# A change to a kernel

A Trainium2 kernel in raw Bass. Each change is traced through the code before it is run; then its result is given, and at the end why.

## The inputs

The reference program's inputs, by name, type and shape:

~~~text
x: float32 [1250, 1024]
src: int32 [40000]
dst: int32 [40000]
L0_gnn_W1: float32 [1024, 1024]
L0_gnn_b1: float32 [1024]
L0_gnn_gamma: float32 [1024]
L0_gnn_beta: float32 [1024]
L0_gnn_W2: float32 [1024, 1024]
L0_gnn_b2: float32 [1024]
L0_mix_Wq: float32 [1024, 1024]
L0_mix_Wk: float32 [1024, 1024]
L0_mix_Wv: float32 [1024, 1024]
L0_mix_proj: float32 [64, 256]
L0_mix_Wo: float32 [1024, 1024]
L0_mix_bo: float32 [1024]
L0_ffn_Wr: float32 [8, 1024]
L0_ffn_W1: float32 [8, 512, 1024]
L0_ffn_W2: float32 [8, 1024, 256]
~~~

## The kernel

This version passes the check below. Parts that the changes do not touch are left out, as marked.

~~~python
from contextlib import ExitStack
import numpy as np
import concourse.bass as bass
from concourse import mybir
F32 = mybir.dt.float32
F32R = mybir.dt.float32r
BF16 = mybir.dt.bfloat16
F16 = mybir.dt.float16
I32 = mybir.dt.int32
ALU = mybir.AluOpType
ACT = mybir.ActivationFunctionType
AX = mybir.AxisListType
N, D = 1250, 1024
T = 125
NT = N // T
KD = D // 128
CW = 418
NP = 3 * CW
NE = 40000
CH = 125
NCH = NE // CH
GC = 4
NG = NCH // GC
HEADS, DH, FEAT = 16, 64, 256
PAIRS = HEADS // 2
EXP, FF = 8, 256
BN_EPS, LN_EPS, ATT_EPS = 1e-5, 1e-5, 1e-8
COMBOS = ((0, 0), (0, 1), (1, 0))
def slab_steps():
    s = [("H", 1, f) for f in range(KD)] + [("H", 2, f) for f in range(KD)]
    s += [("V", 0), ("K", 0), ("Q", 0)]
    for p in range(1, PAIRS):
        s += [("K", p), ("Q", p), ("V", p)]
    s += [("O", f) for f in range(KD)]
    for e in range(EXP):
        s += [("GA", e, 0), ("VA", e, 0), ("GA", e, 1), ("VA", e, 1)]
    return s
SLABS = slab_steps()
SLAB = {k: n for n, k in enumerate(SLABS)}
def steps():
# ... lines 41 to 51 left out
    def with_split(key):
        n = SLAB[key] + 1
        return ([("P", n)] if n < len(SLABS) else []) + [key]
# ... lines 55 to 65 left out
                o.append(("HT", f - 1))
        if layer == 1:
            o.append(("HT", KD - 1))
    o += [("XT", i) for i in range(NT)]
    o += with_split(("V", 0)) + with_split(("K", 0)) + [("VT", 0)] + with_split(("Q", 0))
    for p in range(PAIRS):
        more = p + 1 < PAIRS
        o += [("KK", p, 0)]
        for i in range(1, NT):
            o += [("KK", p, i), ("KV", p, i - 1)]
        o += [("KV", p, NT - 1), ("QP", p, 0, 0), ("S", p), ("QP", p, 0, 1)]
        o += with_split(("K", p + 1)) if more else []
        o += [("AT", p, 0), ("QP", p, 1, 0), ("QP", p, 1, 1)]
        o += with_split(("Q", p + 1)) if more else []
# ... lines 80 to 88 left out
        if j + 1 < NT:
            o.append(("FL", j + 1))
        o.append(("FT", j))
    o += [("R",), ("W2P", 0)]
    for e in range(EXP):
        o += with_split(("GA", e, 0))
        if e:
# ... lines 96 to 99 left out
    return o
ORDER = steps()
PSUM_KINDS = {"G", "GT", "DB", "Z", "H", "HT", "XT", "V", "VT", "K", "Q", "KK", "QP", "AT",
              "O", "OT", "FT", "R", "GA", "VA", "OUT"}
ACT_KINDS = PSUM_KINDS - {"O", "OT", "OUT"} | {"P", "ZP", "S", "AP", "W2P", "LNB"}
DVE_KINDS = {"ZP", "Z", "P", "XT", "VT", "K", "Q", "KK", "S", "QP", "RC", "AP", "O", "OT",
             "FL", "FT", "R", "W2P", "VA", "OUT"}
def numbered(kinds):
    return {k: n + 1 for n, k in enumerate(k for k in ORDER if k[0] in kinds)}
FULL = numbered(PSUM_KINDS)
ACTED = numbered(ACT_KINDS)
DVED = numbered(DVE_KINDS)
def slot_of(key):
    return (FULL[key] - 1) % 2
def freed(key):
    return (FULL[key] - 1) // 2 + 1
def build(nc, x, src_cols, dst_cols, dst_groups, slabs, w2, wr, proj, feat_rows, consts, group_no, tie,
          iota, pe, out):
    ctx = ExitStack()
    with ctx:
        sem = lambda name: ctx.enter_context(nc.semaphore(name))
        small = lambda name, shape, dt=F32: ctx.enter_context(nc.sbuf_tensor(name, shape, dt))
        ident = small("ident", [128, 128])
        onesf = small("onesf", [128, 128])
        ones_r = small("ones_r", [128, 64], F32R)
        zeros = small("zeros", [128, 128], BF16)
        eps = small("eps", [128, 1])
        rows = small("rows", [128, 5 * KD])
        b1c, gammac, betac, b2c, boc = (rows[:, KD * i:KD * i + KD] for i in range(5))
        proj_p = [small(f"proj_{n}", [128, FEAT], F32R) for n in ("hi", "lo")]
        wr_p = [small(f"wr_{n}", [128, KD * EXP], F32R) for n in ("hi", "lo")]
        gno = small("gno", [NG, 2])
        tile_no = small("tile_no", [NG, 2 * NT])
        gmm = small("gmm", [NG, 2])
# ... lines 134 to 153 left out
        def at(name, off, shape, dt=F32):
            return nc.alloc_sbuf_tensor_at(name, shape, dt, offset=base + off)
        BIG = 2 * KD * NP * 4
        big = [at("big_hi", 0, [128, KD, NP], F32R), at("big_lo", BIG // 2, [128, KD, NP], F32R)]
        slab_raw = [at(f"slab_raw{s}", BIG + 4096 * s, [128, KD * 128]) for s in range(2)]
        slab_p = [[at(f"slab_{'hl'[q]}{s}", BIG + 8192 + 8192 * s + 4096 * q, [128, KD, 128], F32R)
                   for q in range(2)] for s in range(2)]
        R = BIG + 24576
        proj_raw = at("proj_raw", BIG + 8192 + 12288, [128, FEAT])
        wr_raw = at("wr_raw", BIG + 8192 + 12288 + 1024, [128, KD * EXP])
        dx = at("dx", 0, [T, NT, D])
        xt = [at(f"xt{s}", 40960 + 4096 * s, [T, D]) for s in range(2)]
        xn = [at(f"xn{s}", 49152 + 4096 * s, [T, D]) for s in range(2)]
# ... lines 167 to 176 left out
        XS = R + 50176
# ... lines 178 to 182 left out
        ZT = XS + 30720
# ... lines 184 to 189 left out
        q_p = [at(f"qT_{'hl'[q]}", R + 5024 * q, [128, NP], F32R) for q in range(2)]
        k_p = [at(f"kT_{'hl'[q]}", R + 10048 + 5024 * q, [128, NP], F32R) for q in range(2)]
        vt = at("vT", R + 20096, [128, NP])
        v_p = [at(f"v_{'hl'[q]}", R + 25120 + 5120 * q, [T, NT, 128], F32R) for q in range(2)]
        qp_p = [at(f"qp_{'hl'[q]}", R + 35360 + 10048 * q, [128, 2, NP], F32R) for q in range(2)]
        xn_in = [at(f"xn_in{s}", R + 35360 + 4096 * s, [T, D]) for s in range(2)]
        kk_p = [[at(f"kk_{'hl'[q]}{s}", R + 55456 + 4096 * s + 2048 * q, [T, 2, FEAT], F32R)
                 for q in range(2)] for s in range(2)]
        s_p = [at(f"s_{'hl'[q]}", R + 63648 + 2048 * q, [128, 2, 2, 128], F32R) for q in range(2)]
        num = at("num", R + 67744, [128, NP])
        nrm = at("nrm", R + 72768, [128, NP])
        att = at("att", R + 77792, [128, NP])
        acc = at("acc", R, [T, NT, D])
        gnn_in = [at(f"gnn_in{s}", R + 40960 + 5024 * s, [128, NP]) for s in range(2)]
        otmp = [at(f"otmp{s}", R + 51008 + 5024 * s, [128, NP]) for s in range(2)]
# ... lines 205 to 210 left out
        w2_raw = at("w2_raw", R + 71104, [128, 2, D])
        w2_p = [at(f"w2_{'hl'[q]}", R + 79296 + 8192 * q, [128, 2, D], F32R) for q in range(2)]
        lg = at("lg", R + 61056, [T, NT, EXP])
        cmp_gt = at("cmp_gt", R + 61376, [T, NT, EXP * EXP])
        cmp_ge = at("cmp_ge", R + 66080, [T, NT, EXP * EXP])
        tie_t = at("tie_t", R + 95680, [T, EXP * EXP])
        rank = at("rank", R + 95936, [T, NT, EXP])
        rsm = at("rsm", R + 96256, [T, 8 * NT])
        rtmp = at("rtmp", R + 96576, [T, NT, EXP])
        slot = [ctx.enter_context(nc.psum_tensor(f"slot{s}", [128, 1536], F32)) for s in range(2)]
        kvb = [ctx.enter_context(nc.psum_tensor(f"kvb{s}", [128, 512], F32)) for s in range(2)]
        xn_d = nc.dram_tensor("xn_d", [N, D], F32, kind="Internal").ap()
        xs_d = [nc.dram_tensor(f"xs_d{i}", [KD, T, NT * 128], F32, kind="Internal").ap() for i in range(2)]
        gnn_d = nc.dram_tensor("gnn_d", [KD, 128, NP], F32, kind="Internal").ap()
        at_d = nc.dram_tensor("at_d", [KD, 128, NP], F32, kind="Internal").ap()
        const_in = sem("const_in")
# ... lines 227 to 256 left out
        gnn_stored = [sem(f"gnn_stored{s}") for s in range(2)]
        xn_landed = [sem(f"xn_landed{s}") for s in range(2)]
        kv_full = sem("kv_full")
# ... lines 260 to 267 left out
        w2_landed = sem("w2_landed")
        act_made = sem("act_made")
        out_stored = sem("out_stored")
        psum_full = sem("psum_full")
        slot_free = [sem(f"slot_free{s}") for s in range(2)]
        act_done = sem("act_done")
        dve_done = sem("dve_done")
        proj_hi = sem("proj_hi")
        proj_lo = sem("proj_lo")
        def chunks(ap):
            return ap.rearrange("p (q c) -> p q c", c=CW)
        def cols(ps, rows_=128):
            return ps[:rows_, :].rearrange("p (q c) -> p q c", c=512)[:, :, :CW]
        def blocks(ps, n, w, rows_):
            return ps[:rows_, :n * 128].rearrange("p (j c) -> p j c", c=128)[:, :, :w]
        block = ctx.enter_context(nc.Block())
        @block.sync
        def _(sp):
            sp.dma_start(dsti[:, :], dst_cols).then_inc(edges_in, 16)
# ... lines 287 to 290 left out
            sp.dma_start(tile_no[:, :], group_no[:, 2:2 + 2 * NT]).then_inc(edges_in, 16)
            sp.dma_start(ident[:, :], consts).then_inc(const_in, 16)
            sp.dma_start(rows[:, :], feat_rows).then_inc(const_in, 16)
            sp.dma_start(proj_raw[0:DH, :], proj).then_inc(const_in, 16)
            sp.dma_start(proj_raw[DH:128, :], proj).then_inc(const_in, 16)
            sp.dma_start(wr_raw[:, :], wr).then_inc(const_in, 16)
            for n in range(2):
                sp.dma_start(slab_raw[n][:, :], slabs[n]).then_inc(slab_landed[n], 16)
            def load_xs(layer, t):
                s = t % 2
                if layer == 1 and t == 0:
                    for r in range(2):
                        sp.wait_ge(x0_stored[r], 16 * NT // 2)
                if layer == 2 and t == 0:
                    sp.wait_ge(h_stored, 16 * KD)
                sp.dma_start(xs_raw[s][:, :, :].rearrange("p j c -> p (j c)"),
                             xs_d[layer - 1][t]).then_inc(xs_landed[s], 16)
            for k in ORDER:
# ... lines 309 to 354 left out
                        sp.wait_ge(psum_full, FULL[k])
                        sp.dma_start(xn_in[i % 2][:, :], xn_d[T * (i + 2):T * (i + 3), :]
                                     ).then_inc(xn_landed[i % 2], 16)
                elif k[0] == "RC":
                    p = k[1]
                    sp.wait_ge(dve_done, DVED[k])
                    sp.dma_start(at_d[p], att[:, :]).then_inc(att_stored, 16)
# ... lines 362 to 402 left out
        def _(pool):
            pool.memset(zeros[:, :], 0.0).then_inc(memset_done, 1)
            pool.memset(onesf[:, :], 1.0).then_inc(memset_done, 1)
            pool.memset(eps[:, :], LN_EPS).then_inc(memset_done, 1)
            pool.memset(adj[:, :, N:NP].bitcast(F32), 0.0).then_inc(memset_done, 1)
            pool.memset(dinv_b[:, N:NP], 0.0).then_inc(memset_done, 1)
            pool.wait_ge(keys_ready, 1)
            pool.partition_all_reduce(key_m[:, :], key_b[:, :], NG, bass.bass_isa.ReduceOp.max
                                      ).then_inc(keys_max, 1)
            for k in ORDER:
                if k[0] == "G":
                    b = k[1]
                    if b == 0:
                        pool.wait_ge(const_in, 16 * 5)
                    pool.wait_ge(act_done, ACTED[k])
                    blk = cnt[b % 2][:, T * b:T * b + T]
                    pool.tensor_tensor(blk, blk, ident[:T, :T], ALU.add).then_inc(diag_added, 1)
                elif k[0] == "LNB":
                    i = k[1]
                    pool.wait_ge(act_done, ACTED[k])
                    pool.wait_ge(pe_landed[i % 2], 16 * (i // 2 + 1))
                    if i >= 2:
                        pool.wait_ge(x0_stored[i % 2], 16 * (i // 2))
                    pool.tensor_tensor(x0t[i % 2][:, :], xn[i % 2][:, :], pet[i % 2][:, :], ALU.add
                                       ).then_inc(x0_ready, 1)
        @block.scalar
        def _(act):
            links = [0]
            def link(ins):
                links[0] += 1
                ins.then_inc(achain, 1)
                act.wait_ge(achain, links[0])
            def done(k, ins, free=True):
                ins.then_inc(act_done, 1)
            copy = lambda o, i, **kw: act.activation(o, i, ACT.Copy, **kw)
            for k in ORDER:
# ... lines 439 to 477 left out
                elif kind == "DEG":
                    act.wait_ge(dinv_ready, 1)
                    act.activation(std[:T, :], nw[:T, 0:NT], ACT.Sqrt).then_inc(deg_sqrt, 1)
                    act.wait_ge(const_in, 16 * 5)
                    copy(proj_p[0][:, :], proj_raw[:, :]).then_inc(proj_hi, 1)
                    copy(wr_p[0][:, :], wr_raw[:, :]).then_inc(proj_hi, 1)
                elif kind == "DB":
                    copy(dinv_b[:, 0:N].rearrange("p (j c) -> p j c", c=T), blocks(ps, NT, T, 128)
                         ).then_inc(act_done, 1)
# ... lines 487 to 496 left out
                elif kind == "P":
                    n = k[1]
                    if n == 0:
                        act.wait_ge(proj_lo, 1)
                    act.wait_ge(slab_landed[n % 2], 16 * (n // 2 + 1))
                    if n >= 2:
                        act.wait_ge(psum_full, FULL[SLABS[n - 2]])
# ... lines 504 to 528 left out
                elif kind == "V":
                    copy(chunks(vt[:, :]), cols(ps)).then_inc(act_done, 1)
                elif kind == "VT":
                    copy(v_p[0][:, :, :].rearrange("p j c -> p (j c)"), ps[:T, :NT * 128]).then_inc(act_done, 1)
                elif kind in ("K", "Q"):
                    copy(chunks((k_p if kind == "K" else q_p)[0][:, :]), cols(ps)).then_inc(act_done, 1)
                elif kind == "KK":
                    act.activation(kk_p[k[2] % 2][0][:, :, :],
                                   ps[:T, :1024].rearrange("p (h c) -> p h c", c=512)[:, :, :FEAT], ACT.Relu
                                   ).then_inc(act_done, 1)
                elif kind == "S":
                    act.wait_ge(kv_full, k[1] + 1)
                    copy(s_p[0][:, :, :, :].rearrange("p h f c -> p (h f c)"), kvb[k[1] % 2][:, :]
                         ).then_inc(act_done, 1)
                elif kind == "QP":
                    act.activation(chunks(qp_p[0][:, k[3], :]), cols(ps), ACT.Relu).then_inc(act_done, 1)
                elif kind == "AT":
# ... lines 546 to 560 left out
                    act.wait_ge(ln2_var, 1)
                    act.activation(std[:T, :], l2mv[:, 1:2 * NT:2], ACT.Sqrt, bias=eps[:T, :]).then_inc(ln2_std, 1)
                elif kind == "R":
                    copy(lg[:, :, :].rearrange("p j e -> p (j e)"), ps[:T, :NT * EXP]).then_inc(act_done, 1)
                    act.wait_ge(exp_in, 1)
                    act.activation(rsm[:, 3 * NT:4 * NT], rsm[:, 2 * NT:3 * NT], ACT.Exp).then_inc(exp_out, 1)
                elif kind == "W2P":
# ... lines 568 to 572 left out
                elif kind == "GA":
                    e, t = k[1], k[2]
                    if e == 0 and t == 0:
                        act.wait_ge(dve_done, DVED[("R",)])
                    elif 2 * e + t:
                        act.wait_ge(act_made, 2 * e + t)
                    act.activation(chunks(sil[:, :]), cols(ps), ACT.Silu).then_inc(act_done, 1)
# ... lines 580 to 584 left out
        def _(dve):
            links = [0]
            def link(ins):
                links[0] += 1
                ins.then_inc(chain, 1)
                dve.wait_ge(chain, links[0])
            def tt(o, a, b, op):
                return dve.tensor_tensor(o, a, b, op)
            def ts(o, a, s1, op0, s2=None, op1=None):
                return dve.tensor_scalar(o, a, s1, s2, op0, op1) if op1 is not None else \
                    dve.tensor_scalar(o, a, s1, None, op0)
            def newton(res, v, root, n, rows_, tmp):
                a, b = tmp[:rows_, 0:n], tmp[:rows_, n:2 * n]
                link(dve.reciprocal(a, root))
                link(tt(b, a, a, ALU.mult))
                link(tt(b, b, v, ALU.mult))
                link(ts(b, b, -0.5, ALU.mult, 1.5, ALU.add))
                return tt(res, a, b, ALU.mult)
# ... lines 603 to 634 left out
            for k in ORDER:
# ... lines 636 to 660 left out
                elif kind == "DEG":
# ... lines 662 to 665 left out
                    link(newton(dinv[:, :], nw[:T, 0:NT], std[:T, :], NT, T, nw[:, NT:3 * NT]))
                    tt(diag[:, :, :], ident[:T, :T].unsqueeze(1).to_broadcast([T, NT, T]),
                       dinv[:, :].unsqueeze(2).to_broadcast([T, NT, T]), ALU.mult).then_inc(diag_ready, 1)
                    dve.wait_ge(proj_hi, 2)
                    tt(proj_p[1][:, :], proj_raw[:, :], proj_p[0][:, :].bitcast(F32), ALU.subtract)
                    tt(wr_p[1][:, :], wr_raw[:, :], wr_p[0][:, :].bitcast(F32), ALU.subtract)
                    dve.memset(ones_r[:, :].bitcast(F32), 1.0).then_inc(proj_lo, 1)
                elif kind == "ZP":
                    _, layer, t = k
                    s_, n = t % 2, (layer - 1) * KD + t
# ... lines 676 to 717 left out
                       big[0][:, :, T * i:T * i + T].bitcast(F32), ALU.subtract).then_inc(dve_done, 1)
                elif kind == "VT":
                    dve.wait_ge(act_done, ACTED[k])
                    tt(v_p[1][:, :, :].rearrange("p j c -> p (j c)"), ps[:T, :NT * 128],
                       v_p[0][:, :, :].bitcast(F32).rearrange("p j c -> p (j c)"), ALU.subtract
                       ).then_inc(dve_done, 1)
                elif kind in ("K", "Q"):
                    parts = k_p if kind == "K" else q_p
# ... lines 726 to 728 left out
                elif kind == "KK":
                    dve.wait_ge(act_done, ACTED[k])
                    dve.scalar_tensor_tensor(
                        out=kk_p[k[2] % 2][1][:, :, :],
                        in0=ps[:T, :1024].rearrange("p (h c) -> p h c", c=512)[:, :, :FEAT], scalar=0.0,
                        in1=kk_p[k[2] % 2][0][:, :, :].bitcast(F32), op0=ALU.max, op1=ALU.subtract
                    ).then_inc(dve_done, 1)
                elif kind == "S":
                    dve.wait_ge(act_done, ACTED[k])
                    tt(s_p[1][:, :, :, :].rearrange("p h f c -> p (h f c)"), kvb[k[1] % 2][:, :],
                       s_p[0][:, :, :, :].bitcast(F32).rearrange("p h f c -> p (h f c)"), ALU.subtract
                       ).then_inc(dve_done, 1)
                elif kind == "QP":
                    dve.wait_ge(act_done, ACTED[k])
                    dve.scalar_tensor_tensor(
# ... lines 744 to 784 left out
                        dve.wait_ge(psum_full, FULL[("FT", j - 2)])
                    ts(flat[j % 2][:, :], acc[:, j, :], l2mv[:, 2 * j:2 * j + 1], ALU.subtract,
                       rstd[:, j:j + 1], ALU.mult).then_inc(dve_done, 1)
                elif kind == "R":
                    dve.wait_ge(act_done, ACTED[k])
                    dve.wait_ge(const_in, 16 * 6)
                    l_, rk, rt = lg[:, :, :], rank[:, :, :], rtmp[:, :, :]
                    sh = [T, NT, EXP, EXP]
                    g4 = cmp_gt[:, :, :].rearrange("p j (e o) -> p j e o", o=EXP)
                    h4 = cmp_ge[:, :, :].rearrange("p j (e o) -> p j e o", o=EXP)
                    me, other = l_.unsqueeze(3).to_broadcast(sh), l_.unsqueeze(2).to_broadcast(sh)
# ... lines 796 to 830 left out
                elif kind == "OUT":
                    e, j = k[1], k[2]
                    dve.wait_ge(psum_full, u)
                    if e:
                        dve.wait_ge(dve_done, DVED[("OUT", e - 1, j)])
                    else:
                        dve.wait_ge(dve_done, DVED[("R",)])
                    dve.scalar_tensor_tensor(out=acc[:, j, :], in0=ps[:T, :D],
                                             scalar=rw[:, j * EXP + e:j * EXP + e + 1],
                                             in1=acc[:, j, :], op0=ALU.mult, op1=ALU.add).then_inc(dve_done, 1)
        @block.tensor
        def _(ten):
# ... lines 843 to 869 left out
            for k in ORDER:
# ... lines 871 to 917 left out
                elif kind in ("H", "V", "K", "Q", "O", "GA", "VA"):
                    if kind == "H" and k[2] == 0:
                        ten.wait_ge(dve_done, DVED[("Z", k[1], KD - 1)])
                    if kind == "V" and k[1] == 0:
                        ten.wait_ge(dve_done, DVED[("XT", NT - 1)])
                    if kind == "GA" and k[1] == 0 and k[2] == 0:
                        ten.wait_ge(dve_done, DVED[("FT", NT - 1)])
# ... lines 925 to 948 left out
                elif kind == "KK":
                    p, i = k[1], k[2]
                    if i == 0:
                        ten.wait_ge(dve_done, DVED[("K", p)])
                    if p == 0 and i == 0:
                        ten.wait_ge(proj_lo, 1)
                    for c, (a, b) in enumerate(COMBOS):
                        for h in range(2):
                            mm = ten.matmul(ps[:T, 512 * h:512 * h + FEAT],
                                            k_p[a][64 * h:64 * h + 64, T * i:T * i + T],
                                            proj_p[b][64 * h:64 * h + 64, :], start=(c == 0), stop=(c == 2))
                elif kind == "KV":
                    p, i = k[1], k[2]
                    ten.wait_ge(dve_done, DVED[("KK", p, i)])
                    if i == 0:
                        ten.wait_ge(dve_done, DVED[("VT", p)])
                        if p >= 2:
                            ten.wait_ge(dve_done, DVED[("S", p - 2)])
                    bank = kvb[p % 2]
                    for h in range(2):
                        for f in range(2):
                            o = 256 * h + 128 * f
                            ov, on = (o, o + 64) if h == 0 else (o + 64, o)
                            first = i == 0 and h == 0 and f == 0
                            for a, b in COMBOS:
                                w = kk_p[i % 2][a][:, h, 128 * f:128 * f + 128]
                                ten.matmul(bank[:, ov:ov + 64], w, v_p[b][:, i, 64 * h:64 * h + 64],
                                           start=(first and (a, b) == (0, 0)), stop=(i == NT - 1),
                                           skip_group_check=True)
                                if (a, b) != (0, 1):
                                    mm = ten.matmul(bank[:, on:on + 64], w, ones_r[:T, :],
                                                    start=False, stop=(i == NT - 1), skip_group_check=True)
                    if i == NT - 1:
                        mm.then_inc(kv_full, 1)
                    continue
                elif kind == "QP":
                    p, h, f = k[1:]
                    if h == 0 and f == 0:
                        ten.wait_ge(dve_done, DVED[("Q", p)])
                    for c, (a, b) in enumerate(COMBOS):
                        for q in range(3):
                            mm = ten.matmul(ps[:, 512 * q:512 * q + CW],
                                            proj_p[a][64 * h:64 * h + 64, 128 * f:128 * f + 128],
                                            q_p[b][64 * h:64 * h + 64, CW * q:CW * q + CW],
                                            start=(c == 0), stop=(c == 2))
                elif kind == "AT":
                    p, h = k[1], k[2]
                    ten.wait_ge(dve_done, DVED[("S", p)])
# ... lines 997 to 1002 left out
                                                start=(f == 0 and c == 0), stop=(f == 1 and c == 2))
                elif kind == "R":
                    ten.wait_ge(dve_done, DVED[("FT", NT - 1)])
                    for j in range(NT):
                        for kt in range(KD):
                            for c, (a, b) in enumerate(COMBOS):
                                mm = ten.matmul(ps[:T, EXP * j:EXP * j + EXP], big[a][:, kt, T * j:T * j + T],
                                                wr_p[b][:, EXP * kt:EXP * kt + EXP],
                                                start=(kt == 0 and c == 0), stop=(kt == KD - 1 and c == 2))
                elif kind == "OUT":
                    e, j = k[1], k[2]
                    if j == 0:
# ... lines 1015 to 1021 left out
                                                start=(f == 0 and c == 0), stop=(f == 1 and c == 2))
                mm.then_inc(psum_full, 1)
UNITS = [k for k in ORDER if k[0] in PSUM_KINDS]
LAST_READER_DVE = {"Z", "XT", "FT", "VT", "K", "Q", "KK", "QP", "O", "OT", "VA", "OUT"}
def encoding():
    pos = np.arange(N, dtype=np.float32)[:, None]
    div = np.exp(np.arange(0, D, 2, dtype=np.float32) * np.float32(-np.log(10000.0) / D)).astype(np.float32)
    ang = (pos * div).astype(np.float32)
    return np.stack([np.sin(ang), np.cos(ang)], axis=-1).reshape(N, D).astype(np.float32)
def kernel(x, src, dst, L0_gnn_W1, L0_gnn_b1, L0_gnn_gamma, L0_gnn_beta, L0_gnn_W2, L0_gnn_b2,
# ... lines 1032 to 1035 left out
    def columns(w):
        return np.asarray(w).reshape(KD, 128, KD, 128).transpose(2, 1, 0, 3).reshape(KD, 128, D)
# ... lines 1038 to 1041 left out
    def slab(key):
        if key[0] in ("GA", "VA"):
            return w1[key[1], int(key[0] == "GA"), key[2]]
        return by_name[key[:2] if key[0] == "H" else key[0]][key[-1]]
    f = np.asarray
    as_cols = lambda v: f(v).reshape(KD, 128).T
    arrays = {
# ... lines 1049 to 1058 left out
        "group_no": np.concatenate([
            np.stack([np.arange(NG) + 1, NG - np.arange(NG)], axis=1),
            np.tile(np.arange(NT) * T, (NG, 1)), np.tile(np.arange(NT) * T + T, (NG, 1))], axis=1
        ).astype(np.float32),
        "tie": np.tile(np.tril(np.ones((EXP, EXP), np.float32), -1).reshape(1, -1), (T, 1)),
        "iota": np.tile(np.arange(N, dtype=np.float16)[None], (T, 1)),
# ... lines 1065 to 1068 left out
    args = {k: nc.dram_tensor(k + "_dram", v.shape, mybir.dt.from_np(v.dtype), kind="ExternalInput").ap()
            for k, v in arrays.items()}
    out = nc.dram_tensor("out_dram", (N, D), F32, kind="ExternalOutput").ap()
# ... lines 1072 to 1075 left out
~~~

## The check

Each version is built for the chip and then run in the instruction-level simulator with its race detector on. The run must end, and the outputs must be finite and agree with the reference within bounds. A version can fail by a data race, a semaphore race, a deadlock, NaN or inf, wrong values, a read of memory that it has not written, or a refusal by the build. The simulator fills memory that was never written with NaN and refuses most reads of bytes that still belong to an earlier tile. The race detector takes semaphore waits and drains, with what follows from them, as order. Queue order serves between TensorE's matmuls and transposes, except in the row-tile case below; on another engine it does not order a compute instruction's write after an earlier compute instruction's read, whatever the distance. It also counts as data races, when nothing orders them, two engines on one PSUM bank and 32-partition quadrant, reads included; two matmuls from different row tiles of one tiling mode into one bank and quadrant; and two Pool instructions in which different Q7 cores both read or both write the same 16 partitions, the cores being counted from each operand's start partition. A wait on an engine's compute instruction covers its earlier compute instructions. Most reads of SBUF or PSUM bytes last written under another tensor's name are refused, padding included.

## Change 1, to the kernel above

~~~diff
--- before.py
+++ after.py
@@ -66,14 +66,14 @@
                 o.append(("HT", f - 1))
         if layer == 1:
             o.append(("HT", KD - 1))
-    o += [("XT", i) for i in range(NT)]
+    o += [("XT", i) for i in range(NT)] + [("MP",)]
     o += with_split(("V", 0)) + with_split(("K", 0)) + [("VT", 0)] + with_split(("Q", 0))
     for p in range(PAIRS):
         more = p + 1 < PAIRS
         o += [("KK", p, 0)]
         for i in range(1, NT):
             o += [("KK", p, i), ("KV", p, i - 1)]
-        o += [("KV", p, NT - 1), ("QP", p, 0, 0), ("S", p), ("QP", p, 0, 1)]
+        o += [("KV", p, NT - 1), ("QP", p, 0, 0), ("KC", p), ("QP", p, 0, 1), ("S", p)]
         o += with_split(("K", p + 1)) if more else []
         o += [("AT", p, 0), ("QP", p, 1, 0), ("QP", p, 1, 1)]
         o += with_split(("Q", p + 1)) if more else []
@@ -89,7 +89,7 @@
         if j + 1 < NT:
             o.append(("FL", j + 1))
         o.append(("FT", j))
-    o += [("R",), ("W2P", 0)]
+    o += [("R",), ("RT",), ("W2P", 0)]
     for e in range(EXP):
         o += with_split(("GA", e, 0))
         if e:
@@ -100,10 +100,10 @@
     return o
 ORDER = steps()
 PSUM_KINDS = {"G", "GT", "DB", "Z", "H", "HT", "XT", "V", "VT", "K", "Q", "KK", "QP", "AT",
-              "O", "OT", "FT", "R", "GA", "VA", "OUT"}
-ACT_KINDS = PSUM_KINDS - {"O", "OT", "OUT"} | {"P", "ZP", "S", "AP", "W2P", "LNB"}
+              "O", "OT", "FT", "R", "RT", "S", "GA", "VA", "OUT"}
+ACT_KINDS = PSUM_KINDS - {"O", "OT", "OUT"} | {"P", "ZP", "KC", "AP", "W2P", "LNB", "MP"}
 DVE_KINDS = {"ZP", "Z", "P", "XT", "VT", "K", "Q", "KK", "S", "QP", "RC", "AP", "O", "OT",
-             "FL", "FT", "R", "W2P", "VA", "OUT"}
+             "FL", "FT", "RT", "W2P", "MP", "VA", "OUT"}
 def numbered(kinds):
     return {k: n + 1 for n, k in enumerate(k for k in ORDER if k[0] in kinds)}
 FULL = numbered(PSUM_KINDS)
@@ -121,13 +121,11 @@
         small = lambda name, shape, dt=F32: ctx.enter_context(nc.sbuf_tensor(name, shape, dt))
         ident = small("ident", [128, 128])
         onesf = small("onesf", [128, 128])
-        ones_r = small("ones_r", [128, 64], F32R)
         zeros = small("zeros", [128, 128], BF16)
         eps = small("eps", [128, 1])
         rows = small("rows", [128, 5 * KD])
         b1c, gammac, betac, b2c, boc = (rows[:, KD * i:KD * i + KD] for i in range(5))
-        proj_p = [small(f"proj_{n}", [128, FEAT], F32R) for n in ("hi", "lo")]
-        wr_p = [small(f"wr_{n}", [128, KD * EXP], F32R) for n in ("hi", "lo")]
+        wr_p = [small(f"wr_{n}", [128, (KD - 1) * 2 * EXP + 128], F32R) for n in ("hilo", "hi0")]
         gno = small("gno", [NG, 2])
         tile_no = small("tile_no", [NG, 2 * NT])
         gmm = small("gmm", [NG, 2])
@@ -159,8 +157,7 @@
         slab_p = [[at(f"slab_{'hl'[q]}{s}", BIG + 8192 + 8192 * s + 4096 * q, [128, KD, 128], F32R)
                    for q in range(2)] for s in range(2)]
         R = BIG + 24576
-        proj_raw = at("proj_raw", BIG + 8192 + 12288, [128, FEAT])
-        wr_raw = at("wr_raw", BIG + 8192 + 12288 + 1024, [128, KD * EXP])
+        wr_raw = at("wr_raw", BIG + 8192 + 12288, [128, KD * EXP])
         dx = at("dx", 0, [T, NT, D])
         xt = [at(f"xt{s}", 40960 + 4096 * s, [T, D]) for s in range(2)]
         xn = [at(f"xn{s}", 49152 + 4096 * s, [T, D]) for s in range(2)]
@@ -190,15 +187,18 @@
         q_p = [at(f"qT_{'hl'[q]}", R + 5024 * q, [128, NP], F32R) for q in range(2)]
         k_p = [at(f"kT_{'hl'[q]}", R + 10048 + 5024 * q, [128, NP], F32R) for q in range(2)]
         vt = at("vT", R + 20096, [128, NP])
-        v_p = [at(f"v_{'hl'[q]}", R + 25120 + 5120 * q, [T, NT, 128], F32R) for q in range(2)]
-        qp_p = [at(f"qp_{'hl'[q]}", R + 35360 + 10048 * q, [128, 2, NP], F32R) for q in range(2)]
-        xn_in = [at(f"xn_in{s}", R + 35360 + 4096 * s, [T, D]) for s in range(2)]
-        kk_p = [[at(f"kk_{'hl'[q]}{s}", R + 55456 + 4096 * s + 2048 * q, [T, 2, FEAT], F32R)
+        v_p = [at(f"v_{'hl'[q]}", R + 25120 + 10240 * q, [T, NT, 256], F32R) for q in range(2)]
+        qp_p = [at(f"qp_{'hl'[q]}", R + 45600 + 10048 * q, [128, 2, NP], F32R) for q in range(2)]
+        xn_in = [at(f"xn_in{s}", R + 45600 + 4096 * s, [T, D]) for s in range(2)]
+        kk_p = [[at(f"kk_{'hl'[q]}{s}", R + 65696 + 4096 * s + 2048 * q, [T, 2 * FEAT], F32R)
                  for q in range(2)] for s in range(2)]
-        s_p = [at(f"s_{'hl'[q]}", R + 63648 + 2048 * q, [128, 2, 2, 128], F32R) for q in range(2)]
-        num = at("num", R + 67744, [128, NP])
-        nrm = at("nrm", R + 72768, [128, NP])
-        att = at("att", R + 77792, [128, NP])
+        s_p = [at(f"s_{'hl'[q]}", R + 73888 + 2048 * q, [128, 2, 2, 128], F32R) for q in range(2)]
+        num = at("num", R + 77984, [128, NP])
+        nrm = at("nrm", R + 83008, [128, NP])
+        att = at("att", R + 88032, [128, NP])
+        proj_raw = at("proj_raw", R + 93056, [128, 2 * FEAT])
+        proj_p = [at(f"proj_{'hl'[q]}", R + 95104 + 2048 * q, [128, 2 * FEAT], F32R) for q in range(2)]
+        kvt = at("kvt", R + 99200, [128, 2 * FEAT])
         acc = at("acc", R, [T, NT, D])
         gnn_in = [at(f"gnn_in{s}", R + 40960 + 5024 * s, [128, NP]) for s in range(2)]
         otmp = [at(f"otmp{s}", R + 51008 + 5024 * s, [128, NP]) for s in range(2)]
@@ -211,6 +211,8 @@
         w2_raw = at("w2_raw", R + 71104, [128, 2, D])
         w2_p = [at(f"w2_{'hl'[q]}", R + 79296 + 8192 * q, [128, 2, D], F32R) for q in range(2)]
         lg = at("lg", R + 61056, [T, NT, EXP])
+        lgt = at("lgt", R + 71104, [2 * EXP, NP])
+        lg2 = at("lg2", R + 76128, [T, NT * 2 * EXP])
         cmp_gt = at("cmp_gt", R + 61376, [T, NT, EXP * EXP])
         cmp_ge = at("cmp_ge", R + 66080, [T, NT, EXP * EXP])
         tie_t = at("tie_t", R + 95680, [T, EXP * EXP])
@@ -218,7 +220,7 @@
         rsm = at("rsm", R + 96256, [T, 8 * NT])
         rtmp = at("rtmp", R + 96576, [T, NT, EXP])
         slot = [ctx.enter_context(nc.psum_tensor(f"slot{s}", [128, 1536], F32)) for s in range(2)]
-        kvb = [ctx.enter_context(nc.psum_tensor(f"kvb{s}", [128, 512], F32)) for s in range(2)]
+        kvb = ctx.enter_context(nc.psum_tensor("kvb", [128, 512], F32))
         xn_d = nc.dram_tensor("xn_d", [N, D], F32, kind="Internal").ap()
         xs_d = [nc.dram_tensor(f"xs_d{i}", [KD, T, NT * 128], F32, kind="Internal").ap() for i in range(2)]
         gnn_d = nc.dram_tensor("gnn_d", [KD, 128, NP], F32, kind="Internal").ap()
@@ -272,14 +274,21 @@
         slot_free = [sem(f"slot_free{s}") for s in range(2)]
         act_done = sem("act_done")
         dve_done = sem("dve_done")
-        proj_hi = sem("proj_hi")
-        proj_lo = sem("proj_lo")
+        wr_zeroed = sem("wr_zeroed")
+        wr_hi = sem("wr_hi")
+        wr_lo = sem("wr_lo")
+        proj_zeroed = sem("proj_zeroed")
+        proj_landed = sem("proj_landed")
         def chunks(ap):
             return ap.rearrange("p (q c) -> p q c", c=CW)
         def cols(ps, rows_=128):
             return ps[:rows_, :].rearrange("p (q c) -> p q c", c=512)[:, :, :CW]
         def blocks(ps, n, w, rows_):
             return ps[:rows_, :n * 128].rearrange("p (j c) -> p j c", c=128)[:, :, :w]
+        def v_cols(v):
+            return v.rearrange("p j (h c) -> p j h c", c=64)[:, :, 0:4:3, :]
+        def v_psum(ps):
+            return ps[:T, :NT * 128].rearrange("p (j h c) -> p j h c", h=2, c=64)
         block = ctx.enter_context(nc.Block())
         @block.sync
         def _(sp):
@@ -291,8 +300,6 @@
             sp.dma_start(tile_no[:, :], group_no[:, 2:2 + 2 * NT]).then_inc(edges_in, 16)
             sp.dma_start(ident[:, :], consts).then_inc(const_in, 16)
             sp.dma_start(rows[:, :], feat_rows).then_inc(const_in, 16)
-            sp.dma_start(proj_raw[0:DH, :], proj).then_inc(const_in, 16)
-            sp.dma_start(proj_raw[DH:128, :], proj).then_inc(const_in, 16)
             sp.dma_start(wr_raw[:, :], wr).then_inc(const_in, 16)
             for n in range(2):
                 sp.dma_start(slab_raw[n][:, :], slabs[n]).then_inc(slab_landed[n], 16)
@@ -355,6 +362,11 @@
                         sp.wait_ge(psum_full, FULL[k])
                         sp.dma_start(xn_in[i % 2][:, :], xn_d[T * (i + 2):T * (i + 3), :]
                                      ).then_inc(xn_landed[i % 2], 16)
+                elif k[0] == "MP":
+                    sp.wait_ge(proj_zeroed, 1)
+                    for h in range(2):
+                        sp.dma_start(proj_raw[DH * h:DH * h + DH, FEAT * h:FEAT * h + FEAT], proj
+                                     ).then_inc(proj_landed, 16)
                 elif k[0] == "RC":
                     p = k[1]
                     sp.wait_ge(dve_done, DVED[k])
@@ -406,6 +418,8 @@
             pool.memset(eps[:, :], LN_EPS).then_inc(memset_done, 1)
             pool.memset(adj[:, :, N:NP].bitcast(F32), 0.0).then_inc(memset_done, 1)
             pool.memset(dinv_b[:, N:NP], 0.0).then_inc(memset_done, 1)
+            pool.memset(wr_p[0][:, :].bitcast(F32), 0.0)
+            pool.memset(wr_p[1][:, :].bitcast(F32), 0.0).then_inc(wr_zeroed, 1)
             pool.wait_ge(keys_ready, 1)
             pool.partition_all_reduce(key_m[:, :], key_b[:, :], NG, bass.bass_isa.ReduceOp.max
                                       ).then_inc(keys_max, 1)
@@ -413,10 +427,17 @@
                 if k[0] == "G":
                     b = k[1]
                     if b == 0:
-                        pool.wait_ge(const_in, 16 * 5)
+                        pool.wait_ge(const_in, 16 * 3)
                     pool.wait_ge(act_done, ACTED[k])
                     blk = cnt[b % 2][:, T * b:T * b + T]
                     pool.tensor_tensor(blk, blk, ident[:T, :T], ALU.add).then_inc(diag_added, 1)
+                elif k[0] == "MP":
+                    pool.wait_ge(dve_done, DVED[("XT", 0)])
+                    for s in range(2):
+                        pool.wait_ge(gnn_stored[s], 16 * KD // 2)
+                    for q in range(2):
+                        pool.memset(v_p[q][:, :, 64:192].bitcast(F32), 1.0 - q)
+                    pool.memset(proj_raw[:, :], 0.0).then_inc(proj_zeroed, 1)
                 elif k[0] == "LNB":
                     i = k[1]
                     pool.wait_ge(act_done, ACTED[k])
@@ -478,9 +499,11 @@
                 elif kind == "DEG":
                     act.wait_ge(dinv_ready, 1)
                     act.activation(std[:T, :], nw[:T, 0:NT], ACT.Sqrt).then_inc(deg_sqrt, 1)
-                    act.wait_ge(const_in, 16 * 5)
-                    copy(proj_p[0][:, :], proj_raw[:, :]).then_inc(proj_hi, 1)
-                    copy(wr_p[0][:, :], wr_raw[:, :]).then_inc(proj_hi, 1)
+                    act.wait_ge(const_in, 16 * 3)
+                    act.wait_ge(wr_zeroed, 1)
+                    for q in range(2):
+                        copy(wr_p[q][:, 0:KD * 2 * EXP].rearrange("p (k e) -> p k e", e=2 * EXP)[:, :, 0:EXP],
+                             wr_raw[:, :].rearrange("p (k e) -> p k e", e=EXP)).then_inc(wr_hi, 1)
                 elif kind == "DB":
                     copy(dinv_b[:, 0:N].rearrange("p (j c) -> p j c", c=T), blocks(ps, NT, T, 128)
                          ).then_inc(act_done, 1)
@@ -497,7 +520,7 @@
                 elif kind == "P":
                     n = k[1]
                     if n == 0:
-                        act.wait_ge(proj_lo, 1)
+                        act.wait_ge(wr_lo, 1)
                     act.wait_ge(slab_landed[n % 2], 16 * (n // 2 + 1))
                     if n >= 2:
                         act.wait_ge(psum_full, FULL[SLABS[n - 2]])
@@ -529,17 +552,19 @@
                 elif kind == "V":
                     copy(chunks(vt[:, :]), cols(ps)).then_inc(act_done, 1)
                 elif kind == "VT":
-                    copy(v_p[0][:, :, :].rearrange("p j c -> p (j c)"), ps[:T, :NT * 128]).then_inc(act_done, 1)
+                    copy(v_cols(v_p[0][:, :, :]), v_psum(ps)).then_inc(act_done, 1)
                 elif kind in ("K", "Q"):
                     copy(chunks((k_p if kind == "K" else q_p)[0][:, :]), cols(ps)).then_inc(act_done, 1)
                 elif kind == "KK":
-                    act.activation(kk_p[k[2] % 2][0][:, :, :],
-                                   ps[:T, :1024].rearrange("p (h c) -> p h c", c=512)[:, :, :FEAT], ACT.Relu
-                                   ).then_inc(act_done, 1)
+                    act.activation(kk_p[k[2] % 2][0][:, :], ps[:T, :2 * FEAT], ACT.Relu).then_inc(act_done, 1)
+                elif kind == "KC":
+                    act.wait_ge(kv_full, k[1] + 1)
+                    copy(kvt[:, :], kvb[:, :]).then_inc(act_done, 1)
                 elif kind == "S":
-                    act.wait_ge(kv_full, k[1] + 1)
-                    copy(s_p[0][:, :, :, :].rearrange("p h f c -> p (h f c)"), kvb[k[1] % 2][:, :]
-                         ).then_inc(act_done, 1)
+                    copy(s_p[0][:, :, :, :].rearrange("p h f c -> p (h f c)"), ps[:, :512]).then_inc(act_done, 1)
+                elif kind == "MP":
+                    act.wait_ge(proj_landed, 32)
+                    copy(proj_p[0][:, :], proj_raw[:, :]).then_inc(act_done, 1)
                 elif kind == "QP":
                     act.activation(chunks(qp_p[0][:, k[3], :]), cols(ps), ACT.Relu).then_inc(act_done, 1)
                 elif kind == "AT":
@@ -561,7 +586,9 @@
                     act.wait_ge(ln2_var, 1)
                     act.activation(std[:T, :], l2mv[:, 1:2 * NT:2], ACT.Sqrt, bias=eps[:T, :]).then_inc(ln2_std, 1)
                 elif kind == "R":
-                    copy(lg[:, :, :].rearrange("p j e -> p (j e)"), ps[:T, :NT * EXP]).then_inc(act_done, 1)
+                    copy(chunks(lgt[:, :]), cols(ps, 2 * EXP)).then_inc(act_done, 1)
+                elif kind == "RT":
+                    copy(lg2[:, :], ps[:T, :NT * 2 * EXP]).then_inc(act_done, 1)
                     act.wait_ge(exp_in, 1)
                     act.activation(rsm[:, 3 * NT:4 * NT], rsm[:, 2 * NT:3 * NT], ACT.Exp).then_inc(exp_out, 1)
                 elif kind == "W2P":
@@ -573,7 +600,7 @@
                 elif kind == "GA":
                     e, t = k[1], k[2]
                     if e == 0 and t == 0:
-                        act.wait_ge(dve_done, DVED[("R",)])
+                        act.wait_ge(dve_done, DVED[("RT",)])
                     elif 2 * e + t:
                         act.wait_ge(act_made, 2 * e + t)
                     act.activation(chunks(sil[:, :]), cols(ps), ACT.Silu).then_inc(act_done, 1)
@@ -666,10 +693,10 @@
                     link(newton(dinv[:, :], nw[:T, 0:NT], std[:T, :], NT, T, nw[:, NT:3 * NT]))
                     tt(diag[:, :, :], ident[:T, :T].unsqueeze(1).to_broadcast([T, NT, T]),
                        dinv[:, :].unsqueeze(2).to_broadcast([T, NT, T]), ALU.mult).then_inc(diag_ready, 1)
-                    dve.wait_ge(proj_hi, 2)
-                    tt(proj_p[1][:, :], proj_raw[:, :], proj_p[0][:, :].bitcast(F32), ALU.subtract)
-                    tt(wr_p[1][:, :], wr_raw[:, :], wr_p[0][:, :].bitcast(F32), ALU.subtract)
-                    dve.memset(ones_r[:, :].bitcast(F32), 1.0).then_inc(proj_lo, 1)
+                    dve.wait_ge(wr_hi, 2)
+                    w3 = wr_p[0][:, 0:KD * 2 * EXP].rearrange("p (k e) -> p k e", e=2 * EXP)
+                    tt(w3[:, :, EXP:], wr_raw[:, :].rearrange("p (k e) -> p k e", e=EXP),
+                       w3[:, :, 0:EXP].bitcast(F32), ALU.subtract).then_inc(wr_lo, 1)
                 elif kind == "ZP":
                     _, layer, t = k
                     s_, n = t % 2, (layer - 1) * KD + t
@@ -718,8 +745,7 @@
                        big[0][:, :, T * i:T * i + T].bitcast(F32), ALU.subtract).then_inc(dve_done, 1)
                 elif kind == "VT":
                     dve.wait_ge(act_done, ACTED[k])
-                    tt(v_p[1][:, :, :].rearrange("p j c -> p (j c)"), ps[:T, :NT * 128],
-                       v_p[0][:, :, :].bitcast(F32).rearrange("p j c -> p (j c)"), ALU.subtract
+                    tt(v_cols(v_p[1][:, :, :]), v_psum(ps), v_cols(v_p[0][:, :, :].bitcast(F32)), ALU.subtract
                        ).then_inc(dve_done, 1)
                 elif kind in ("K", "Q"):
                     parts = k_p if kind == "K" else q_p
@@ -729,14 +755,17 @@
                 elif kind == "KK":
                     dve.wait_ge(act_done, ACTED[k])
                     dve.scalar_tensor_tensor(
-                        out=kk_p[k[2] % 2][1][:, :, :],
-                        in0=ps[:T, :1024].rearrange("p (h c) -> p h c", c=512)[:, :, :FEAT], scalar=0.0,
-                        in1=kk_p[k[2] % 2][0][:, :, :].bitcast(F32), op0=ALU.max, op1=ALU.subtract
+                        out=kk_p[k[2] % 2][1][:, :], in0=ps[:T, :2 * FEAT], scalar=0.0,
+                        in1=kk_p[k[2] % 2][0][:, :].bitcast(F32), op0=ALU.max, op1=ALU.subtract
                     ).then_inc(dve_done, 1)
                 elif kind == "S":
                     dve.wait_ge(act_done, ACTED[k])
-                    tt(s_p[1][:, :, :, :].rearrange("p h f c -> p (h f c)"), kvb[k[1] % 2][:, :],
+                    tt(s_p[1][:, :, :, :].rearrange("p h f c -> p (h f c)"), ps[:, :512],
                        s_p[0][:, :, :, :].bitcast(F32).rearrange("p h f c -> p (h f c)"), ALU.subtract
+                       ).then_inc(dve_done, 1)
+                elif kind == "MP":
+                    dve.wait_ge(act_done, ACTED[k])
+                    tt(proj_p[1][:, :], proj_raw[:, :], proj_p[0][:, :].bitcast(F32), ALU.subtract
                        ).then_inc(dve_done, 1)
                 elif kind == "QP":
                     dve.wait_ge(act_done, ACTED[k])
@@ -785,10 +814,12 @@
                         dve.wait_ge(psum_full, FULL[("FT", j - 2)])
                     ts(flat[j % 2][:, :], acc[:, j, :], l2mv[:, 2 * j:2 * j + 1], ALU.subtract,
                        rstd[:, j:j + 1], ALU.mult).then_inc(dve_done, 1)
-                elif kind == "R":
-                    dve.wait_ge(act_done, ACTED[k])
-                    dve.wait_ge(const_in, 16 * 6)
+                elif kind == "RT":
+                    dve.wait_ge(act_done, ACTED[k])
+                    dve.wait_ge(const_in, 16 * 4)
                     l_, rk, rt = lg[:, :, :], rank[:, :, :], rtmp[:, :, :]
+                    two = lg2[:, :].rearrange("p (j e) -> p j e", e=2 * EXP)
+                    link(tt(l_, two[:, :, 0:EXP], two[:, :, EXP:], ALU.add))
                     sh = [T, NT, EXP, EXP]
                     g4 = cmp_gt[:, :, :].rearrange("p j (e o) -> p j e o", o=EXP)
                     h4 = cmp_ge[:, :, :].rearrange("p j (e o) -> p j e o", o=EXP)
@@ -834,7 +865,7 @@
                     if e:
                         dve.wait_ge(dve_done, DVED[("OUT", e - 1, j)])
                     else:
-                        dve.wait_ge(dve_done, DVED[("R",)])
+                        dve.wait_ge(dve_done, DVED[("RT",)])
                     dve.scalar_tensor_tensor(out=acc[:, j, :], in0=ps[:T, :D],
                                              scalar=rw[:, j * EXP + e:j * EXP + e + 1],
                                              in1=acc[:, j, :], op0=ALU.mult, op1=ALU.add).then_inc(dve_done, 1)
@@ -918,6 +949,8 @@
                 elif kind in ("H", "V", "K", "Q", "O", "GA", "VA"):
                     if kind == "H" and k[2] == 0:
                         ten.wait_ge(dve_done, DVED[("Z", k[1], KD - 1)])
+                    if kind == "Q" and k[1] == 0:
+                        ten.wait_ge(dve_done, DVED[("MP",)])
                     if kind == "V" and k[1] == 0:
                         ten.wait_ge(dve_done, DVED[("XT", NT - 1)])
                     if kind == "GA" and k[1] == 0 and k[2] == 0:
@@ -950,47 +983,38 @@
                     p, i = k[1], k[2]
                     if i == 0:
                         ten.wait_ge(dve_done, DVED[("K", p)])
-                    if p == 0 and i == 0:
-                        ten.wait_ge(proj_lo, 1)
                     for c, (a, b) in enumerate(COMBOS):
-                        for h in range(2):
-                            mm = ten.matmul(ps[:T, 512 * h:512 * h + FEAT],
-                                            k_p[a][64 * h:64 * h + 64, T * i:T * i + T],
-                                            proj_p[b][64 * h:64 * h + 64, :], start=(c == 0), stop=(c == 2))
+                        mm = ten.matmul(ps[:T, :2 * FEAT], k_p[a][:, T * i:T * i + T], proj_p[b][:, :],
+                                        start=(c == 0), stop=(c == 2))
                 elif kind == "KV":
                     p, i = k[1], k[2]
                     ten.wait_ge(dve_done, DVED[("KK", p, i)])
                     if i == 0:
                         ten.wait_ge(dve_done, DVED[("VT", p)])
-                        if p >= 2:
-                            ten.wait_ge(dve_done, DVED[("S", p - 2)])
-                    bank = kvb[p % 2]
+                        if p:
+                            ten.wait_ge(act_done, ACTED[("KC", p - 1)])
                     for h in range(2):
-                        for f in range(2):
-                            o = 256 * h + 128 * f
-                            ov, on = (o, o + 64) if h == 0 else (o + 64, o)
-                            first = i == 0 and h == 0 and f == 0
-                            for a, b in COMBOS:
-                                w = kk_p[i % 2][a][:, h, 128 * f:128 * f + 128]
-                                ten.matmul(bank[:, ov:ov + 64], w, v_p[b][:, i, 64 * h:64 * h + 64],
-                                           start=(first and (a, b) == (0, 0)), stop=(i == NT - 1),
-                                           skip_group_check=True)
-                                if (a, b) != (0, 1):
-                                    mm = ten.matmul(bank[:, on:on + 64], w, ones_r[:T, :],
-                                                    start=False, stop=(i == NT - 1), skip_group_check=True)
+                        for c, (a, b) in enumerate(COMBOS):
+                            mm = ten.matmul(kvb[:, FEAT * h:FEAT * h + FEAT], v_p[a][:, i, 128 * h:128 * h + 128],
+                                            kk_p[i % 2][b][:, FEAT * h:FEAT * h + FEAT],
+                                            start=(i == 0 and h == 0 and c == 0), stop=(i == NT - 1),
+                                            skip_group_check=True)
                     if i == NT - 1:
                         mm.then_inc(kv_full, 1)
                     continue
+                elif kind == "S":
+                    ten.wait_ge(act_done, ACTED[("KC", k[1])])
+                    for q in range(4):
+                        mm = ten.transpose(ps[:, 128 * q:128 * q + 128], kvt[:, 128 * q:128 * q + 128], ident[:, :])
                 elif kind == "QP":
                     p, h, f = k[1:]
                     if h == 0 and f == 0:
                         ten.wait_ge(dve_done, DVED[("Q", p)])
+                    o = FEAT * h + 128 * f
                     for c, (a, b) in enumerate(COMBOS):
                         for q in range(3):
-                            mm = ten.matmul(ps[:, 512 * q:512 * q + CW],
-                                            proj_p[a][64 * h:64 * h + 64, 128 * f:128 * f + 128],
-                                            q_p[b][64 * h:64 * h + 64, CW * q:CW * q + CW],
-                                            start=(c == 0), stop=(c == 2))
+                            mm = ten.matmul(ps[:, 512 * q:512 * q + CW], proj_p[a][:, o:o + 128],
+                                            q_p[b][:, CW * q:CW * q + CW], start=(c == 0), stop=(c == 2))
                 elif kind == "AT":
                     p, h = k[1], k[2]
                     ten.wait_ge(dve_done, DVED[("S", p)])
@@ -1003,12 +1027,18 @@
                                                 start=(f == 0 and c == 0), stop=(f == 1 and c == 2))
                 elif kind == "R":
                     ten.wait_ge(dve_done, DVED[("FT", NT - 1)])
+                    for kt in range(KD):
+                        for a in range(2):
+                            for q in range(3):
+                                mm = ten.matmul(ps[:, 512 * q:512 * q + CW],
+                                                wr_p[a][:, 2 * EXP * kt:2 * EXP * kt + 128],
+                                                big[a][:, kt, CW * q:CW * q + CW],
+                                                start=(kt == 0 and a == 0), stop=(kt == KD - 1 and a == 1))
+                elif kind == "RT":
+                    ten.wait_ge(act_done, ACTED[("R",)])
                     for j in range(NT):
-                        for kt in range(KD):
-                            for c, (a, b) in enumerate(COMBOS):
-                                mm = ten.matmul(ps[:T, EXP * j:EXP * j + EXP], big[a][:, kt, T * j:T * j + T],
-                                                wr_p[b][:, EXP * kt:EXP * kt + EXP],
-                                                start=(kt == 0 and c == 0), stop=(kt == KD - 1 and c == 2))
+                        mm = ten.transpose(ps[:T, 2 * EXP * j:2 * EXP * j + 2 * EXP], lgt[:, T * j:T * j + T],
+                                           ident[:2 * EXP, :2 * EXP])
                 elif kind == "OUT":
                     e, j = k[1], k[2]
                     if j == 0:
@@ -1022,7 +1052,7 @@
                                                 start=(f == 0 and c == 0), stop=(f == 1 and c == 2))
                 mm.then_inc(psum_full, 1)
 UNITS = [k for k in ORDER if k[0] in PSUM_KINDS]
-LAST_READER_DVE = {"Z", "XT", "FT", "VT", "K", "Q", "KK", "QP", "O", "OT", "VA", "OUT"}
+LAST_READER_DVE = {"Z", "XT", "FT", "VT", "K", "Q", "KK", "QP", "S", "O", "OT", "VA", "OUT"}
 def encoding():
     pos = np.arange(N, dtype=np.float32)[:, None]
     div = np.exp(np.arange(0, D, 2, dtype=np.float32) * np.float32(-np.log(10000.0) / D)).astype(np.float32)
~~~

### Trace

1. Hunks in order.
 - ORDER gains MP after XT, KC and a moved S, and RT after R. The kind sets follow; DVE loses R and gains RT and MP.
 - `ones_r` goes. `wr_p` becomes [128, 240] ("hilo", "hi0"). `proj_raw` and `proj_p` move to R+93056..99200, with `kvt` after them to R+101248.
 - `v_p` becomes [T, NT, 256]; `qp_p`, `xn_in`, `kk_p`, `s_p`, `num`, `nrm` and `att` shift up 10240 bytes.
 - `lgt` is placed at R+71104 and `lg2` at R+76128.
 - `kvb` becomes one bank. Semaphores: `wr_zeroed`, `wr_hi`, `wr_lo`, `proj_zeroed`, `proj_landed`.
 - `const_in` counts drop by two. SP, Pool, ACT, DVE and TensorE branches follow.

2. `wr_p`. Width is 7*16+128 = 240. Pool zeroes both and the second memset increments `wr_zeroed`; ACT waits 1, writes columns 16k..16k+7 of both, `wr_hi` reaches 2; DVE waits 2 and writes 16k+8..16k+15 of part 0. R slices run from 0:128 (kt=0) through 48:176 (kt=3) to 112:240 (kt=7), all written. Rows 0-7 get hi*hi + lo*hi and rows 8-15 get hi*lo, the same three products as before. Rows 16-127 are junk and `cols(ps, 2 * EXP)` never reads them. This closes.

3. Constants. Ident, rows and wr make 3*16, which Pool and ACT now await; the tie load makes the fourth and RT awaits 64. Its issue line is left out. `tie_t` at R+95680 now lies inside `proj_p[0]` (95104..97152), where nothing of attention lay before. Whether the load comes after the last QP cannot be read here; it remains open.

4. MP chain. Pool waits `DVED[("XT", 0)]` and both `gnn_stored` at 64, sets v columns 64:192 to 1.0 and 0.0, zeroes `proj_raw`, then increments `proj_zeroed`. SP loads two diagonal blocks, `proj_landed` reaches 32, ACT copies hi, DVE subtracts, and TensorE Q0 waits `DVED[("MP",)]`. KK 0 and KV 0 follow Q 0 on TensorE, so the ones columns are ordered too. XT 0 done implies every H done, so older readers of those bytes are past. No loop: gnn stores precede MP in ORDER.

5. KV maths. `v_cols` takes 64-column groups 0 and 3. Head 0 stationary is [V, ones], head 1 is [ones, V]. The combos give v_hi*k_hi, v_hi*k_lo and v_lo*k_hi, with lo ones zero. Only i=0, h=0, c=0 starts; as the Trainium skill says of PSUM, that clears the bits of the whole 2 KiB bank on the written quadrants, so head 1's first matmul overwrites columns 256-511. For p=0, 3 and 7, KC waits `kv_full` 1, 4 and 8; the next KV i=0 waits `ACTED[("KC", p-1)]`, so bank and reader are apart.

6. S. TensorE waits KC and transposes four 128-column blocks q = 2h+f, matching the `s_p` (h f c) order and the old V/ones halves. `kvt` rewritten at KC p: `kv_full` p+1 comes after S p-1 in TensorE order. `s_p` rewritten at S p: AT p-1 precedes it. S joins `LAST_READER_DVE`, and DVE waits ACT before reading the slot. ORDER QP00, KC, QP01, S holds no cycle.

7. KK writes ps[:T, :512], one bank; QP reads block-diagonal columns 256h+128f, so cross-head products are zero. `xn_in[1]`, 49696..53792, now reaches past R+50176 where XS begins; the guard of its first load is left out.

8. R to RT. ACT R copies 16 rows into `lgt`; RT waits it, ten transposes of [16, 125] land at 16j, last 144:160. ACT copies 160 columns to `lg2`; DVE adds halves into `lg` under `link`. Old padding columns 1250-1253 of `big` yield values that the T*j slices never use.

9. The bytes of `lgt`: R+71104 to R+76120 on partitions 0-15; `lg2`: R+76128 to R+76768 on 125 partitions. `w2_raw` is [128, 2, D], R+71104 to R+79296, so both lie inside it. In the old layout `lg`, `cmp_gt`, `cmp_ge`, `tie_t`, `rank`, `rsm` and `rtmp` all stand outside 71104..95680, keeping router scratch clear of `w2_raw` and `w2_p`. Question: is the first w2 load ordered after RT's reads?

10. The load's line is left out. No printed Pool, DVE or ACT branch issues it, and `w2_landed` says it is a DMA. What could it wait for? The diff does not alter its hunk, so it names no `("RT",)` key; `DVED[("R",)]` would no longer exist, and every printed use of it was renamed, so it waited for no DVE finish of R. A wait on `FULL` or `ACTED` of R would still build but passes before RT's TensorE read of `lgt` and before DVE's read of `lg2`. The first keyed events after RT are W2P 0, which needs the load itself, and GA 0, after W2P 0 on ACT; on TensorE GA 0 needs no W2P 0 and comes after RT's read of `lgt`, but not after DVE's read of `lg2`. So none of the ordinary keyed waits reaches past DVE's part of RT; a relative count, such as one less than `DVED[k]` at W2P 0, would.

11. Consequence: the DMA write of `w2_raw` and ACT's writes of `lgt` and `lg2`, with TensorE's and DVE's reads of them, share bytes with no semaphore found between them. ACT's W2P 0 comes later, behind ACT's wait for `exp_in`, which orders that reader only. If the load is early, `lgt` tramples landed w2 bytes as well.

12. Space. The named top rises from R+96896 to R+101248 (4352 bytes) while the named small tensors shrink by 896. The base and the GNN top are left out, so no total can be formed.

13. Weighing. The algebra, the banks and the MP chain close. The overlay of `lgt`/`lg2` on `w2_raw` is the leading fault, since the unchanged load has no evident wait past RT; `tie_t` inside `proj_p` is second. Wrong values would follow only after the race is reported. The forecast is a data race on the `w2_raw` bytes, with doubt because the load's own wait is unprinted.

Verdict before the run: it fails with a data race (chance of passing: 37 in 100).

### Result

The version failed with a data race.

~~~text
RaceCondition: Single-core race (core 0)
WRITE(lgt_141) without proper synchronization with prior op WRITE(w2_raw_137) that updates w2_landed to 16, but this WRITE only waited on w2_landed >= 0. The prior op is SDMA packets on HWDGE queue of SP (qSPDynamicHW) engines 0,1,2,3,4,5,6,7,8,9,10,11,12,13,14,15 (#176 on engine 0).
Prior Instruction I-485 :  SP DMACopy wait:S[dve_done]>=268 out=[dt.float32@w2_raw_137_set:[[2048, 128], [1, 2048]]] in=[dt.float32@w2_dram_set:[[2048, 128], [1, 2048]]] queue=qSPDynamicHW mode=Copy oob_is_err=True cce_op=AluOpType.bypass single_packet=False ant_dge_precooked=True  update:S[w2_landed]+=16
Current Instruction I-1579 : ACT Activation wait:S[psum_full]>=266 out=[dt.float32@lgt_141_set:[[1254, 16], [1, 1254]]] in=[dt.float32@slot1_set:[[1536, 16], [512, 3], [1, 418]], 0, 1, 0] func=ActivationFunctionType.Copy  update:S[act_done]++1
~~~

## Trying a fix

Steps 9 to 11 found it. The SP load of `w2_raw` waits only for `dve_done` 268; ACT's R write of `lgt`, waiting for `psum_full` 266, never waits for `w2_landed` 16. `lg2` shares the slip. Both need bytes outside `w2_raw`, since the load's line is unprinted.

~~~diff
--- before.py
+++ after.py
@@ -212,6 +212,6 @@
         w2_p = [at(f"w2_{'hl'[q]}", R + 79296 + 8192 * q, [128, 2, D], F32R) for q in range(2)]
         lg = at("lg", R + 61056, [T, NT, EXP])
-        lgt = at("lgt", R + 71104, [2 * EXP, NP])
-        lg2 = at("lg2", R + 76128, [T, NT * 2 * EXP])
+        lgt = at("lgt", R + 66080, [2 * EXP, NP])
+        lg2 = at("lg2", R + 63936, [T, NT * 2 * EXP])
         cmp_gt = at("cmp_gt", R + 61376, [T, NT, EXP * EXP])
         cmp_ge = at("cmp_ge", R + 66080, [T, NT, EXP * EXP])
~~~

`lgt` needs 5016 bytes and ends at R+71096, below `w2_raw`; `cmp_ge` beneath it is written only after ACT's RT copy, hence after the transposes. `lg2`, 640 bytes, fits between `cmp_gt` and `cmp_ge`. GA waits for DVE's RT, so later scratch is ordered. The top is unchanged. Risks are left-out tensors in those gaps, likely expert scratch, and a later fault such as `tie_t` or wrong values. Chance of passing: 80 in 100.

The patched version passed the check.

The run confirms that the moved tiles clear the reported race and that nothing behind it fails the check; the patched version was not run on a chip. The patch cures the overlap and gives up neither the early w2 load nor the router change. It rests on a guess that the left-out tensors there are idle. The `lg2` line was not tested alone. Holding the load until DVE's RT has finished, with the tie load issued ahead of it, would also order these accesses, but that was not run, and the load's line is left out.

## Why change 1 failed

The rule behind the message is that a write to bytes which a DMA wrote earlier must be ordered after that DMA; here a wait on its semaphore, or an order that follows from such a wait, would have done that. Before the change, none of the printed router scratch lay in the bytes of `w2_raw`, so the early load was safe.

A chip would meet the fault too (not run). If w2 landed first, `lgt` and `lg2` destroy expert weights before W2P 0 reads them; if it landed between the write of the logits and their read, the logits are lost. The Trainium skill's DMA page says only the full completion semaphore shows that data has landed.

The trace in hindsight. The cause is the one forecast. Steps 9 and 10 decided it, and hold: the bytes of both tiles lie inside `w2_raw`, and no ordinary keyed wait of the unaltered load could reach past DVE's part of RT. Step 10 worked by elimination over a left-out line and left a relative count open; the message closes that by reporting the pair as unordered. Step 10's list of the first keyed events after RT passes over the split P 49, which ORDER places between W2P 0 and GA 0; it comes after W2P 0 as well, so the conclusion stands. Step 11 expected the DMA against both tiles; the message names the `lgt` write, and the `lg2` pair was not run alone. The open doubts of steps 3 and 7, `tie_t` inside `proj_p[0]` and `xn_in[1]` past R+50176, are still in the patched version, which the check accepts.

To carry over. When a change places a new scratch tile at a hand-written offset, list every tile whose bytes it covers, and for each, find the order that puts the scratch after that tile's last use, or the order that holds the tile's fill back until the scratch has been read. For a tile that a DMA fills ahead of its use, a wait on that DMA's semaphore alone is not enough: it orders the two writes, but the scratch would still destroy data that has not yet been read.
